# Software-pipelining the shared-expert FFN across token groups: a third PSUM pair for gate/up, double-buffered hidden rows, reordered table work

A Trainium2 kernel in raw Bass, reviewed for correctness before it was run.

## The reference

~~~python
import numpy as np
import jax
import jax.numpy as jnp
def _softmax(x, axis=-1):
    return jax.nn.softmax(x, axis=axis)
def _gelu(x):
    return jax.nn.gelu(x, approximate=True)
def _silu(x):
    return jax.nn.silu(x)
def _sigmoid(x):
    return jax.nn.sigmoid(x)
def _layernorm(x, axis=-1, eps=1e-05):
    m = jnp.mean(x, axis=axis, keepdims=True)
    v = jnp.var(x, axis=axis, keepdims=True)
    return (x - m) / jnp.sqrt(v + eps)
def _scatter_add(tgt, idx, src, axis=0):
    return tgt.at[idx].add(src)
def _segment_sum(src, seg, n):
    return jax.ops.segment_sum(src, seg, n)
kernel_name = 'mk_decoder_postln_d1_seqx_r8_6c7853'
def setup_inputs(seed: int=0):
    np.random.seed(seed)
    _w = jnp.asarray
    def _rec_inputs():
        import jax
        import jax.numpy as jnp
        _rk = jax.random.key(seed)
        x = 7.22e-05 + 1 * jax.random.normal(jax.random.fold_in(_rk, 1), (32, 64, 256), jnp.float32)
        _lenS = 64 - jax.random.randint(jax.random.fold_in(_rk, 7), (32,), 0, max(1, 64 // 4) + 1, jnp.int32)
        _lenS2 = 64 - jax.random.randint(jax.random.fold_in(_rk, 8), (32,), 0, max(1, 64 // 4) + 1, jnp.int32)
        _ctx_512P = jax.random.normal(jax.random.fold_in(_rk, 11), (32, 16, 64), jnp.float32)
        _ctx_512c = jax.random.dirichlet(jax.random.fold_in(_rk, 511), 0.3 * jnp.ones((16,), jnp.float32), (32, 64))
        _ctx_512t = jnp.einsum('bsk,bkd->bsd', _ctx_512c, _ctx_512P)
        _ctx_512t = _ctx_512t * jax.lax.rsqrt(jnp.mean(jnp.square(_ctx_512t)) + 1e-12) * 0.953939
        ctx_512 = -0.000514642 + 1.00011 * (_ctx_512t + 0.3 * jax.random.normal(jax.random.fold_in(_rk, 611), (32, 64, 64), jnp.float32))
        return (x, ctx_512)
    x, ctx_512 = _rec_inputs()
    def _L0_attn_setup():
        import jax, jax.numpy as jnp
        import numpy as np
        import math
        B, S, D, H = (4, 256, 256, 16)
        HD = D // H
        def _alibi_slopes(n_heads):
            return jnp.asarray([2.0 ** (-8.0 / n_heads * (h + 1)) for h in range(n_heads)], dtype=jnp.float32)
        key = jax.random.key(seed)
        ks = jax.random.split(key, 10)
        w = lambda k: jax.random.normal(k, (D, D), dtype=jnp.float32) * 0.02
        b = lambda k: jax.random.normal(k, (D,), dtype=jnp.float32) * 0.01
        return {'hidden_states': jax.random.normal(ks[0], (B, S, D), dtype=jnp.float32), 'Wq': w(ks[1]), 'bq': b(ks[2]), 'Wk': w(ks[3]), 'bk': b(ks[4]), 'Wv': w(ks[5]), 'bv': b(ks[6]), 'Wo': w(ks[7]), 'bo': b(ks[8]), 'alibi_slopes': _alibi_slopes(H)}
    _L0_attn_all = _L0_attn_setup()
    _L0_attn_in = {k: v for k, v in _L0_attn_all.items() if k in ('Wq', 'bq', 'Wk', 'bk', 'Wv', 'bv', 'Wo', 'bo', 'alibi_slopes')}
    del _L0_attn_all
    def _L0_xattn_setup():
        import jax, jax.numpy as jnp
        import numpy as np
        import math
        NUM_Q_HEADS = 32
        NUM_KV_HEADS = 8
        key = jax.random.key(seed)
        k1, k2, k3 = jax.random.split(key, 3)
        B, S, E = (2, 256, 256)
        kv_E = NUM_KV_HEADS * (E // NUM_Q_HEADS)
        q = jax.random.normal(k1, (B, S, E), dtype=jnp.float32)
        k = jax.random.normal(k2, (B, S, kv_E), dtype=jnp.float32)
        v = jax.random.normal(k3, (B, S, kv_E), dtype=jnp.float32)
        return {'q': q, 'k': k, 'v': v}
    _L0_xattn_all = _L0_xattn_setup()
    _L0_xattn_in = {k: v for k, v in _L0_xattn_all.items() if k in ()}
    del _L0_xattn_all
    def _L0_ffn_setup():
        import jax, jax.numpy as jnp
        import numpy as np
        HIDDEN = 256
        FFN = 176
        N_EXPERTS = 64
        TOP_K = 6
        N_SHARED = 2
        SHARED_FFN = FFN * N_SHARED
        ROUTED_SCALING = 1.0
        EPS = 1e-20
        def _moe_forward(x, gate_w, w_gate_up, w_down, ws_gate_up, ws_down):
            T = x.shape[0]
            logits = jnp.einsum('th,eh->te', x.astype(jnp.float32), gate_w.astype(jnp.float32))
            scores = jax.nn.softmax(logits, axis=-1)
            topk_w, topk_ids = jax.lax.top_k(scores, TOP_K)
            topk_w = topk_w / (jnp.sum(topk_w, axis=-1, keepdims=True) + EPS)
            topk_w = topk_w * ROUTED_SCALING
            comb = jnp.zeros((T, N_EXPERTS), dtype=x.dtype)
            comb = comb.at[jnp.arange(T)[:, None], topk_ids].add(topk_w.astype(x.dtype))
            gu = jnp.einsum('th,efh->tef', x, w_gate_up)
            g, u = (gu[..., :FFN], gu[..., FFN:])
            act = jax.nn.silu(g) * u
            act = act * comb[:, :, None]
            routed = jnp.einsum('tef,ehf->th', act, w_down)
            sgu = jnp.einsum('th,fh->tf', x, ws_gate_up)
            sg, su = (sgu[..., :SHARED_FFN], sgu[..., SHARED_FFN:])
            shared = jnp.einsum('tf,hf->th', jax.nn.silu(sg) * su, ws_down)
            return routed + shared
        key = jax.random.key(seed)
        k0, k1, k2, k3, k4, k5 = jax.random.split(key, 6)
        hidden_states = jax.random.normal(k0, (1, 32, HIDDEN), dtype=jnp.float32)
        gate_w = jax.random.normal(k1, (N_EXPERTS, HIDDEN), dtype=jnp.float32) * 0.05
        w_gate_up = jax.random.normal(k2, (N_EXPERTS, 2 * FFN, HIDDEN), dtype=jnp.float32) * 0.02
        w_down = jax.random.normal(k3, (N_EXPERTS, HIDDEN, FFN), dtype=jnp.float32) * 0.02
        ws_gate_up = jax.random.normal(k4, (2 * SHARED_FFN, HIDDEN), dtype=jnp.float32) * 0.02
        ws_down = jax.random.normal(k5, (HIDDEN, SHARED_FFN), dtype=jnp.float32) * 0.02
        return {'hidden_states': hidden_states, 'gate_w': gate_w, 'w_gate_up': w_gate_up, 'w_down': w_down, 'ws_gate_up': ws_gate_up, 'ws_down': ws_down}
    _L0_ffn_all = _L0_ffn_setup()
    _L0_ffn_in = {k: v for k, v in _L0_ffn_all.items() if k in ('gate_w', 'w_gate_up', 'w_down', 'ws_gate_up', 'ws_down')}
    del _L0_ffn_all
    return {'x': x, 'ctx_512': ctx_512, 'L0_attn_Wq': _L0_attn_in['Wq'], 'L0_attn_bq': _L0_attn_in['bq'], 'L0_attn_Wk': _L0_attn_in['Wk'], 'L0_attn_bk': _L0_attn_in['bk'], 'L0_attn_Wv': _L0_attn_in['Wv'], 'L0_attn_bv': _L0_attn_in['bv'], 'L0_attn_Wo': _L0_attn_in['Wo'], 'L0_attn_bo': _L0_attn_in['bo'], 'L0_attn_alibi_slopes': _L0_attn_in['alibi_slopes'], 'L0_ffn_gate_w': _L0_ffn_in['gate_w'], 'L0_ffn_w_gate_up': _L0_ffn_in['w_gate_up'], 'L0_ffn_w_down': _L0_ffn_in['w_down'], 'L0_ffn_ws_gate_up': _L0_ffn_in['ws_gate_up'], 'L0_ffn_ws_down': _L0_ffn_in['ws_down']}
def reference(x, ctx_512, L0_attn_Wq, L0_attn_bq, L0_attn_Wk, L0_attn_bk, L0_attn_Wv, L0_attn_bv, L0_attn_Wo, L0_attn_bo, L0_attn_alibi_slopes, L0_ffn_gate_w, L0_ffn_w_gate_up, L0_ffn_w_down, L0_ffn_ws_gate_up, L0_ffn_ws_down):
    import jax
    import jax.numpy as jnp
    def _L0_attn_ref(hidden_states, Wq, bq, Wk, bk, Wv, bv, Wo, bo, alibi_slopes):
        import jax, jax.numpy as jnp
        import numpy as np
        import math
        B, S, D, H = (4, 256, 256, 16)
        HD = D // H
        def _alibi_slopes(n_heads):
            return jnp.asarray([2.0 ** (-8.0 / n_heads * (h + 1)) for h in range(n_heads)], dtype=jnp.float32)
        Bn, t, _ = hidden_states.shape
        split = lambda x: x.reshape(Bn, t, H, HD).transpose(0, 2, 1, 3)
        q = split(hidden_states @ Wq.T + bq)
        k = split(hidden_states @ Wk.T + bk)
        v = split(hidden_states @ Wv.T + bv)
        scores = jnp.einsum('bhsd,bhtd->bhst', q, k)
        pos = jnp.arange(t)
        rel = (pos[None, :] - pos[:, None]).astype(scores.dtype)
        bias = alibi_slopes[:, None, None] * rel
        scores = (scores + bias[None]) / math.sqrt(HD)
        scores = 30.0 * jnp.tanh(scores / 30.0)
        causal = pos[:, None] >= pos[None, :]
        scores = jnp.where(causal[None, None], scores, -jnp.inf)
        probs = jax.nn.softmax(scores, axis=-1)
        ctx = jnp.einsum('bhst,bhtd->bhsd', probs, v)
        ctx = ctx.transpose(0, 2, 1, 3).reshape(Bn, t, D)
        return ctx @ Wo.T + bo
    def _L0_xattn_ref(q, k, v):
        import jax, jax.numpy as jnp
        import numpy as np
        import math
        NUM_Q_HEADS = 32
        NUM_KV_HEADS = 8
        B, S, E = q.shape
        H, KV = (NUM_Q_HEADS, NUM_KV_HEADS)
        D = E // H
        G = H // KV
        scale = math.sqrt(D)
        qh = q.reshape(B, S, KV, G, D).transpose(0, 2, 3, 1, 4)
        kh = k.reshape(B, S, KV, D).transpose(0, 2, 1, 3)
        vh = v.reshape(B, S, KV, D).transpose(0, 2, 1, 3)
        scores = jnp.einsum('bkgsd,bktd->bkgst', qh, kh) / scale
        weights = jax.nn.softmax(scores, axis=-1)
        out = jnp.einsum('bkgst,bktd->bkgsd', weights, vh)
        return out.transpose(0, 3, 1, 2, 4).reshape(B, S, E)
    def _L0_ffn_ref(hidden_states, gate_w, w_gate_up, w_down, ws_gate_up, ws_down):
        import jax, jax.numpy as jnp
        import numpy as np
        HIDDEN = 256
        FFN = 176
        N_EXPERTS = 64
        TOP_K = 6
        N_SHARED = 2
        SHARED_FFN = FFN * N_SHARED
        ROUTED_SCALING = 1.0
        EPS = 1e-20
        def _moe_forward(x, gate_w, w_gate_up, w_down, ws_gate_up, ws_down):
            T = x.shape[0]
            logits = jnp.einsum('th,eh->te', x.astype(jnp.float32), gate_w.astype(jnp.float32))
            scores = jax.nn.softmax(logits, axis=-1)
            topk_w, topk_ids = jax.lax.top_k(scores, TOP_K)
            topk_w = topk_w / (jnp.sum(topk_w, axis=-1, keepdims=True) + EPS)
            topk_w = topk_w * ROUTED_SCALING
            comb = jnp.zeros((T, N_EXPERTS), dtype=x.dtype)
            comb = comb.at[jnp.arange(T)[:, None], topk_ids].add(topk_w.astype(x.dtype))
            gu = jnp.einsum('th,efh->tef', x, w_gate_up)
            g, u = (gu[..., :FFN], gu[..., FFN:])
            act = jax.nn.silu(g) * u
            act = act * comb[:, :, None]
            routed = jnp.einsum('tef,ehf->th', act, w_down)
            sgu = jnp.einsum('th,fh->tf', x, ws_gate_up)
            sg, su = (sgu[..., :SHARED_FFN], sgu[..., SHARED_FFN:])
            shared = jnp.einsum('tf,hf->th', jax.nn.silu(sg) * su, ws_down)
            return routed + shared
        B, S, H = hidden_states.shape
        x = hidden_states.reshape(-1, H)
        out = _moe_forward(x, gate_w, w_gate_up, w_down, ws_gate_up, ws_down)
        return out.reshape(B, S, H)
    x = _layernorm(x + _L0_attn_ref(x, L0_attn_Wq, L0_attn_bq, L0_attn_Wk, L0_attn_bk, L0_attn_Wv, L0_attn_bv, L0_attn_Wo, L0_attn_bo, L0_attn_alibi_slopes), axis=-1)
    x = _layernorm(x + _L0_xattn_ref(x, ctx_512, ctx_512), axis=-1)
    x = _layernorm(x + _L0_ffn_ref(x, L0_ffn_gate_w, L0_ffn_w_gate_up, L0_ffn_w_down, L0_ffn_ws_gate_up, L0_ffn_ws_down), axis=-1)
    return x
_drawn_inputs = setup_inputs
def setup_inputs(seed=0):
    import zlib
    import numpy as np
    out = dict(_drawn_inputs(seed))
    spreads = {}
    factors = {'L0_attn_Wq': 8.0,
     'L0_attn_bq': 25.872,
     'L0_attn_Wk': 8.0,
     'L0_attn_bk': 64.0,
     'L0_attn_bv': 8.0,
     'L0_attn_bo': 6.3,
     'L0_attn_alibi_slopes': 7.555,
     'L0_ffn_gate_w': 8.0,
     'L0_ffn_w_gate_up': 8.0,
     'L0_ffn_w_down': 8.0,
     'L0_ffn_ws_gate_up': 2.846,
     'L0_ffn_ws_down': 2.844}
    for name, (base, spread) in spreads.items():
        noise = np.random.default_rng([zlib.crc32(name.encode()), seed]).standard_normal(out[name].shape)
        drawn = base * np.exp(spread * noise) if base else spread * noise
        out[name] = jnp.asarray(drawn.astype(out[name].dtype))
    for name, factor in factors.items():
        out[name] = (out[name] * factor).astype(out[name].dtype)
    return out
~~~

## The kernel before

This version passed the check below.

Parts that the change does not touch are left out, as marked.

~~~python
from contextlib import ExitStack
import concourse.bass as bass
from concourse import mybir
ALU = mybir.AluOpType
ACT = mybir.ActivationFunctionType
AX = mybir.AxisListType.X
F32 = mybir.dt.float32
I32 = mybir.dt.int32
U32 = mybir.dt.uint32
P = 128
D = 256
KC = D // P
B, S = 32, 64
T = B * S
NT = T // P
H, HD = 16, 16
XH, XD, KV = 32, 8, 8
XG = XH // KV
HC = XH // KC
NE, F, TOPK = 64, 176, 6
FH = F // 2
SF = 352
SFC = ((0, 128), (128, 128), (256, 96))
LN_EPS, TOP_EPS = 1e-5, 1e-20
CAP = 30.0
ROW = 272
C_TOK, C_W, C_E = D, D + 1, D + 1 + TOPK
REGION = T + P
PAD_ROW = NE * REGION
NB = 160
WS = 4
WGU, WDN = KC * 2 * F, 2 * D
W_SLOT = WGU + WDN
XS = 4
GROUP = 4
N512 = 512
def wait(eng, sem, value):
    if isinstance(value, int) and value <= 0:
        return
    eng.wait_ge(sem, value)
class Steps:
    def __init__(self, eng, sem, run, total, spare=None):
        self.eng, self.sem, self.base, self.total, self.n = eng, sem, run * total, total, 0
        self.spare = spare
    def then(self, instruction, alone=False):
        self.n += 1
        assert self.n <= self.total
# ... lines 48 to 51 left out
NEWTON = 3
GUESS = 0x5F3759DF
NEWTON_STEPS = 2 + 2 * NEWTON
# ... lines 55 to 61 left out
def decoder(nc, x, xT, ctxT, ctx, wqT, wkT, wvT, woT, bq, bk, bv, bo, slopes, gwT, wgu, wdn, wsgu, wsda, wsdb, out):
    with ExitStack() as stack:
        def sb(name, shape, dt=F32):
            return stack.enter_context(nc.sbuf_tensor(name, shape, dt))
        def sem(name):
            return stack.enter_context(nc.semaphore(name))
        rows_d = nc.dram_tensor("rows_d", [PAD_ROW + P, ROW], F32, kind="Internal").ap()
        acc_d = nc.dram_tensor("acc_d", [XS * (T + P), D], F32, kind="Internal").ap()
        tab_d = nc.dram_tensor("tab_d", [8, P], F32, kind="Internal").ap()
        tabi_d = nc.dram_tensor("tabi_d", [8, P], I32, kind="Internal").ap()
        ps = stack.enter_context(nc.psum_tensor("ps", [P, 8, N512], F32))
# ... lines 73 to 79 left out
        NV = NT * H * 2 * (HD + 1)
        reg_v = sb("reg_v", [P, NV])
        v_sb = reg_v[:, :].rearrange("p (i h b e) -> p i h b e", i=NT, h=H, b=2)
        XP = HC * S
        xprob = reg_v[:, 0:4 * XP].rearrange("p (r c n) -> p r c n", r=2, c=KC)
        x2T = reg_v[:, 4 * XP:4 * XP + KC * T].rearrange("p (c t) -> p c t", c=KC)
        NQ = 2 * KC * 8 * P
# ... lines 87 to 101 left out
        XK = KC * HC * P
        xkeys = [a[:, 0:XK].rearrange("p (c h t) -> p c h t", c=KC, h=HC) for a in (wring, reg_qk)]
        prob = sb("prob", [P, 2, H * S])
        bias = sb("bias", [P, H, S])
        cbuf = sb("cbuf", [P, 4 * D])
        ctxn, ctxnT = (cbuf[:, q * 2 * D:(q + 1) * 2 * D].rearrange("p (r n) -> p r n", r=2) for q in range(2))
        NXV = 2 * KV * 2 * (XD + 1)
        xvr = cbuf[:, 0:2 * NXV].rearrange("p (r b k n) -> p r b k n", r=2, b=2, k=KV)
        x1r = sb("x1r", [P, 2, D])
        x1T = sb("x1T", [P, 2, KC, P])
        xpT = prob
        xval = sb("xval", [P, B, KV, 2, XD + 1])
        NVR = 2 * H * (HD + 1)
        vbuf = sb("vbuf", [P, 2 * NVR])
        vr = vbuf[:, :].rearrange("p (r h n) -> p r h n", r=2, h=H)
        x2r = vbuf[:, 0:2 * D].rearrange("p (r n) -> p r n", r=2)
        x2Tr = vbuf[:, 2 * D:4 * D].rearrange("p (r c t) -> p r c t", r=2, c=KC)
        res = sb("res", [P, 2, D])
        wq_sb, wk_sb, wv_sb, wo_sb = (sb(n, [P, KC, D]) for n in ("wq_sb", "wk_sb", "wv_sb", "wo_sb"))
        bq_sb, bk_sb = sb("bq_sb", [P, KC]), sb("bk_sb", [P, KC])
        bv_sb, bo_sb = sb("bv_sb", [P, D]), sb("bo_sb", [P, D])
        sl_sb = sb("sl_sb", [P, H])
        gw_sb = sb("gw_sb", [P, KC, NE])
        wsgu_sb = sb("wsgu_sb", [P, KC, 2 * SF])
        wsd_sb = sb("wsd_sb", [P, 3, D])
        sgate = prob[:, 0, 0:2 * N512].rearrange("p (r n) -> p r n", r=2)
        shid = reg_v[:, 0:3 * N512].rearrange("p (f n) -> p f n", f=3)
        ident, ones, tri = sb("ident", [P, P]), sb("ones", [P, P]), sb("tri", [P, P])
        rel_i, rel, mask = sb("rel_i", [P, S], I32), sb("rel", [P, S]), sb("mask", [P, S])
        ei_i, ei, eo = sb("ei_i", [P, NE], I32), sb("ei", [P, NE]), sb("eo", [P, NE])
        bi_i, bi = sb("bi_i", [P, 2], I32), sb("bi", [P, 2])
        pad = sb("pad", [P, ROW])
        crec = sb("crec", [P, 2, 8, 2])
        xmax = sb("xmax", [P, KC, HC])
        xrec = sb("xrec", [P, XH])
        lstats, lmv, lrs = sb("lstats", [P, 6]), sb("lmv", [P, 2]), sb("lrs", [P, 1])
        ltmp, ltmpi, nblki, wsi = sb("ltmp", [P, 2]), sb("ltmpi", [P, 1], I32), sb("nblki", [P, NE], I32), sb("wsi", [P, 2], I32)
        logit, lmax, lnmax = sb("logit", [P, NE]), sb("lmax", [P, 1]), sb("lnmax", [P, 1])
        pexp, psum, prs, pr = sb("pexp", [P, NE]), sb("psum", [P, 1]), sb("prs", [P, 1]), sb("pr", [P, NE])
        top, topi, topf = sb("top", [P, 8]), sb("topi", [P, 8], U32), sb("topf", [P, 8])
        tsum, trec = sb("tsum", [P, 1]), sb("trec", [P, 1])
        hot = reg_q[:, 0:2 * TOPK * NE].rearrange("p (r k e) -> p r k e", r=2, k=TOPK)
        hpos = reg_q[:, 2 * TOPK * NE:3 * TOPK * NE].rearrange("p (k e) -> p k e", k=TOPK)
        xtmp = reg_q[:, 3 * TOPK * NE:3 * TOPK * NE + D]
        sel, pos, slotf = sb("sel", [P, 2, NE]), sb("pos", [P, NE]), sb("slotf", [P, TOPK])
        slot = sb("slot", [P, NT * 8], I32)
        off = sb("off", [P, NE])
        at_tables = 3 * TOPK * NE + D
        nblk, pre0, pre1, start, rowof, ge_end, ge_start, inb = (
            reg_q[:, at_tables + n * NE:at_tables + (n + 1) * NE] for n in range(8))
        pre = [pre0, pre1]
        cols, ns = sb("cols", [P, 8]), sb("ns", [P, 2])
        tcol, tcoli = x1r[0:8, 0, 0:P], x1r[0:8, 0, P:2 * P].bitcast(I32)
        tab = bias[0:1, :, :].rearrange("p h s -> p (h s)").bitcast(I32)
        offi, endi = (x1r[0:1, 1, n * NE:(n + 1) * NE].bitcast(I32) for n in range(2))
# ... lines 157 to 197 left out
        N_PADS = XS * (T + P) // P + 1 + NE // 2
        RA_N, RB_N, XN_N = 8, 3, 3
# ... lines 200 to 221 left out
        def _(sp):
# ... lines 223 to 226 left out
            for n in range(T // N512):
                sp.dma_start(xT_sb[:, :, n * N512:(n + 1) * N512], xT[:, :, n * N512:(n + 1) * N512]).then_inc(l_xT[n], 16)
            sp.dma_start(wv_sb[:], wvT).then_inc(l_wv, 16)
            sp.dma_start(bv_sb[:], bv.to_broadcast([P, D])).then_inc(l_wv, 16)
# ... lines 231 to 236 left out
            sp.dma_start(gw_sb[:], gwT).then_inc(l_late, 16)
            sp.dma_start(wsgu_sb[:], wsgu).then_inc(l_late, 16)
            sp.dma_start(wsd_sb[:, 0:2, :], wsda).then_inc(l_late, 16)
            sp.dma_start(wsd_sb[0:SFC[2][1], 2, :], wsdb).then_inc(l_late, 16)
            sp.wait_ge(dinit, 3)
            for j in range(XS * (T + P) // P):
# ... lines 243 to 246 left out
            def q_tile(i, r, n):
                wait(sp, sc_mm, i - 1)
                for h in range(8):
                    p = slice(HD * h, HD * (h + 1))
                    sp.dma_start(qdiag[p, r, :, h, :], qT[p, :, bass.ds(i * P, P)]).then_inc(qd_in[r], 16)
            for i in range(2):
                q_tile(i, i, 0)
            sp.wait_ge(qk_ev, 2 * KC * (T // N512))
            with sp.Fori(1, NT // 2) as g:
                for r in range(2):
# ... lines 257 to 278 left out
            with sp.Fori(0, NE // 2) as e:
                at_row = sp.value_load(offi[0:1, bass.ds(e, 1)], min_val=0, max_val=PAD_ROW)
                sp.dma_start(rows_d[bass.ds(at_row, P), :], pad[:]).then_inc(pads, 16)
            sp.wait_ge(tb_row, 2)
            sp.dma_start(tabi_d, tcoli).then_inc(tb_d, 16)
            sp.dma_start(tab_d, tcol).then_inc(tb_d, 16)
            sp.wait_ge(tb_d, 32)
            sp.dma_start(tab, tabi_d.rearrange("(o a) n -> o (a n)", o=1)).then_inc(tb_in, 16)
# ... lines 287 to 305 left out
            def acc_tile(i, q):
                wait(sp, f_sum, i - XS + 1)
                sp.dma_start(accl[:, q, :, :], acc_tiles[:, bass.ds(i * P, P), :].rearrange("a p d -> p a d")).then_inc(ac_in[q], 16)
            for i in range(XS):
# ... lines 310 to 314 left out
        def _(pool):
            g = nc.gpsimd
            g.memset(ident[:], 0.0).then_inc(c_pool, 1)
            g.memset(tri[:], 1.0).then_inc(c_pool, 1)
            g.memset(ones[:], 1.0).then_inc(const, 1)
# ... lines 320 to 346 left out
            pool.wait_ge(qk_ev, 2 * KC)
            pool.wait_ge(v_ev, 2 * GROUP)
            def key_tile(i, r):
                if not (isinstance(i, int) and i < 2):
# ... lines 351 to 365 left out
            def self_step(i, r):
                if isinstance(i, int) and i == 0:
                    pool.wait_ge(qk_ev, 2 * KC * (T // N512))
                    pool.wait_ge(v_ev, 2 * NT)
                if there(i, 2):
# ... lines 371 to 404 left out
            def add_block(n, q):
                pool.wait_ge(b_y, n * XS + q + 1)
                wait(pool, added[q], n * 16)
                pool.sem_inc(pool_waited, 1)
                g.indirect_dma_start(
# ... lines 410 to 419 left out
        def _(sc):
# ... lines 421 to 429 left out
            def self_step(i, r):
                if there(i, -1):
                    j = i - 1
                    sc.wait_ge(ctx_t, j + 1)
                    wait(sc, o_mm, j - 1)
                    a.activation(ctxnT[:, 1 - r, :].rearrange("p (q b s) -> p b q s", q=2, b=2),
                                 ps[:, 6, 0:D].rearrange("p (b q s) -> p b q s", b=2, q=2), ACT.Copy).then_inc(ctx_ev, 1)
                if there(i, 1):
# ... lines 438 to 441 left out
                    sc.wait_ge(tanhed, j + 1)
                    a.activation(prob[:, 1 - r, :], prob[:, 1 - r, :], ACT.Exp, scale=CAP).then_inc(exped, 1)
            tiles(sc, self_step, 1, 1)
            def cross_exp(i, r, c):
# ... lines 446 to 452 left out
            def cross_step(i, r):
# ... lines 454 to 463 left out
                if there(i, -1):
                    j = i - 1
                    sc.wait_ge(x2_done, j + 1)
                    a.activation(x_sb[:, bass.ds(j, 1), 0:D].rearrange("p i d -> p (i d)"), x2r[:, 1 - r, :],
                                 ACT.Copy).then_inc(x2r_out, 1)
                    sc.wait_ge(x2_t, j + 1)
                    wait(sc, lg_mm, j - 1)
                    a.activation(x2Tr[:, 1 - r, :, :].rearrange("p c t -> p (c t)"), xT_ps, ACT.Copy).then_inc(x2_ev, 1)
                    a.activation(x2T[:, :, bass.ds(j * P, P)], xT_ps.rearrange("p (c t) -> p c t", c=KC),
                                 ACT.Copy).then_inc(x2T_in, 1)
                if there(i, 1):
                    cross_exp(i + 1, 1 - r, 1)
                if there(i):
                    cross_evict(i, 1)
                if there(i, -1):
                    j = i - 1
                    sc.wait_ge(lg_max, j + 1)
                    a.activation(pexp[:], logit[:], ACT.Exp, bias=lnmax[:, 0:1], accum_out=psum[:]).then_inc(lg_exp, 1)
                if there(i, 3):
                    j = i + 3
                    sc.wait_ge(x1_done, j + 1)
                    wait(sc, x1_t, j - 1)
                    a.activation(x1r[:, 1 - r, :], x_sb[:, bass.ds(j, 1), 0:D].rearrange("p i d -> p (i d)"),
                                 ACT.Copy).then_inc(x1r_in, 1)
            tiles(sc, cross_step, 3, 2)
            with sc.Fori(0, T // N512) as n:
                for f in range(3):
                    m, q = SFC[f][1], f % 2
                    sc.wait_ge(sg_mm, n * 3 + (f + 1))
                    if f >= 2:
                        sc.wait_ge(sh_in, n * 3 + (f - 1))
                    a.activation(sgate[0:m, q, :], ps[0:m, 2 * q, :], ACT.Silu).then_inc(sg_act, 1)
            sc.wait_ge(tb_in, 32)
            sc.wait_ge(scat, 16 * TOPK * NT)
            sc.wait_ge(pads, 16 * N_PADS)
            sc.wait_ge(pool_pads, 16 * (NE // 2))
            sc.wait_ge(sc_mm, NT)
            def rows_in(b, q):
                at_row = sc.value_load(tab[0:1, bass.ds(b + 2 * P, 1)], min_val=0, max_val=PAD_ROW)
                if not (isinstance(b, int) and b < XS):
                    sc.wait_ge(b_t1, b - XS + 1)
                    sc.wait_ge(b_meta, (b - XS) * 3 + 3)
                sc.dma_start(xg[:, q, :], rows_d[bass.ds(at_row, P), :]).then_inc(xg_in[q], 16)
            for b in range(XS):
                rows_in(b, b)
            def block_step(b, r, q, first=False, more=True, rows=True):
                if not first:
                    sc.wait_ge(b_t2, b + 1)
                    wait(sc, b_dn, b)
                    a.activation(actT[0:FH, r, :], ps[0:FH, 4 + r, 0:2 * P], ACT.Copy).then_inc(b_actT, 1)
                if more:
                    sc.wait_ge(b_gu, b + 2)
                    wait(sc, b_act, b)
                    a.activation(gate[:, 1 - r, :], ps[:, 2 + (1 - r), 0:F], ACT.Silu).then_inc(b_silu, 1)
                if rows and not first:
                    rows_in(b + XS, q)
            def group(n, last=False):
                for q in range(XS):
                    block_step(n * XS + q, q % 2, q, more=not last or q + 1 < XS, rows=not last)
# ... lines 523 to 527 left out
            def out_tile(g, q):
                i = g * XS + q
                sc.wait_ge(f_stat, g * 2 + 2)
                wait(sc, stored[q], g * 16)
                a.activation(outr[:, q, :], ps[:, bank + q, 0:D], ACT.Identity,
                             bias=fnm[:, bass.ds(i, 1)], scale=frs[:, bass.ds(i, 1)]).then_inc(f_out, 1)
# ... lines 534 to 547 left out
        def _(pe):
            mm = pe.matmul
            pe.wait_ge(l_wqk, 64)
            for n in range(T // N512):
# ... lines 552 to 562 left out
                for j in range(GROUP):
                    i = n * GROUP + j
                    if n:
                        pe.wait_ge(v_ev, 2 * (i - GROUP) + 2)
                    for k in range(KC):
                        last = mm(ps[:, 4 + j, 0:D], xT_sb[:, k, i * P:(i + 1) * P], wv_sb[:, k, :],
# ... lines 569 to 574 left out
            def self_step(i, r):
                if there(i, 1):
                    j, q = i + 1, 1 - r
                    pe.wait_ge(qd_in[q], ((j - q) // 2 + 1) * 128 if isinstance(j, int) else (j - q) * 64 + 128)
                    pe.wait_ge(kr_in[q], ((j - q) // 2 + 1) * 16 if isinstance(j, int) else (j - q) * 8 + 16)
                    wait(pe, biased, j - 1)
                    for c in range(KC):
                        for b in range(2):
# ... lines 583 to 585 left out
                if there(i, -1):
                    j, q = i - 1, 1 - r
                    pe.wait_ge(ctx_n, j + 1)
                    wait(pe, ctx_ev, j)
                    for b in range(2):
                        last = pe.transpose(ps[:, 6, b * P:(b + 1) * P], ctxn[:, q, b * P:(b + 1) * P], ident[:])
                    last.then_inc(ctx_t, 1)
                if there(i):
                    pe.wait_ge(vr_in[r], ((i - r) // 2 + 1) * 16 if isinstance(i, int) else (i - r) * 8 + 16)
                    pe.wait_ge(masked, i + 1)
                    wait(pe, ctx_n, i - 1)
                    for h in range(H):
                        last = mm(ps[(h % 2) * S:(h % 2 + 1) * S, 4 + r, (h // 2) * 34:(h // 2 + 1) * 34],
# ... lines 599 to 602 left out
                if there(i, -1):
                    j, q = i - 1, 1 - r
                    pe.wait_ge(ctx_ev, j + 1)
                    wait(pe, o_res, j)
                    for q2 in range(2):
                        last = mm(ps[:, 7, 0:D], ctxnT[:, q, q2 * P:(q2 + 1) * P], wo_sb[:, q2, :],
# ... lines 609 to 634 left out
            def values(i, r, c):
                pe.wait_ge(xp_ev, i * KC + c + 1)
                if c == 0:
                    wait(pe, xc_free, i)
                    pe.wait_ge(xvr_in[r], ((i - r) // 2 + 1) * 16 if isinstance(i, int) else (i - r) * 8 + 16)
                for n in range(8):
# ... lines 641 to 647 left out
            def cross_step(i, r):
                if there(i, 1):
                    scores(i + 1, 1 - r, 0)
                if there(i, 2):
# ... lines 652 to 655 left out
                    else:
                        wait(pe, x1_ev, j)
                    for c in range(KC):
                        last = pe.transpose(xT_ps[:, c * P:(c + 1) * P], x1r[:, r, c * P:(c + 1) * P], ident[:])
# ... lines 660 to 662 left out
                if there(i, -2):
# ... lines 664 to 668 left out
                    mm(rk_ps[:, 0:NE], tri[:], sel[:, r, :], start=True, stop=True)
                    mm(rk_ps[:, NE:2 * NE], ones[:], sel[:, r, :], start=True, stop=True).then_inc(rk_mm, 1)
                if there(i, 1):
                    scores(i + 1, 1 - r, 1)
                if there(i, -1):
                    pe.wait_ge(x2_done, i)
                    if there(i, -2):
                        pe.wait_ge(rk_free, i - 1)
                    elif there(i, 2):
                        pe.wait_ge(x1_ev, i + 3)
                    for c in range(KC):
                        last = pe.transpose(xT_ps[:, c * P:(c + 1) * P], x2r[:, 1 - r, c * P:(c + 1) * P], ident[:])
                    last.then_inc(x2_t, 1)
                if there(i):
                    values(i, r, 0)
                    turn(i, r, 1)
                if there(i, -1):
                    pe.wait_ge(x2_ev, i)
                    pe.wait_ge(x2T_in, i)
                    for c in range(KC):
                        last = mm(lg_ps, x2Tr[:, 1 - r, c, :], gw_sb[:, c, :], start=(c == 0), stop=(c == KC - 1))
                    last.then_inc(lg_mm, 1)
                if there(i):
                    values(i, r, 1)
            tiles(pe, cross_step, 2, 2)
            pe.wait_ge(x2T_in, NT)
            pe.wait_ge(xs_sub, KC * NT)
            def shared_group(n):
                for f in range(3):
                    f0, m = SFC[f]
                    q = f % 2
                    if f >= 2:
                        pe.wait_ge(sh_in, n * 3 + (f - 1))
                    for u in range(2):
                        for k in range(KC):
                            last = mm(ps[0:m, 2 * q + u, :], wsgu_sb[:, k, u * SF + f0:u * SF + f0 + m],
                                      x2T[:, k, bass.ds(n * N512, N512)], start=(k == 0), stop=(k == KC - 1))
                    last.then_inc(sg_mm, 1)
                pe.wait_ge(sh_in, n * 3 + 3)
                for j in range(GROUP):
                    if j >= 2:
                        pe.wait_ge(sd_ev, n * GROUP + (j - 1))
                    for f in range(3):
                        m = SFC[f][1]
                        last = mm(ps[:, 4 + j % 2, 0:D], shid[0:m, f, j * P:(j + 1) * P], wsd_sb[0:m, f, :],
                                  start=(f == 0), stop=(f == 2))
                    last.then_inc(sd_mm, 1)
                pe.wait_ge(sd_ev, n * GROUP + 4)
            for n in range(2):
                shared_group(n)
            pe.wait_ge(tb_cols, 1)
            pe.transpose(ps[0:8, 7, 0:P], cols[:, 0:8], ident[:]).then_inc(tb_t, 1)
            with pe.Fori(2, T // N512) as n:
                shared_group(n)
            pe.wait_ge(tb_in, 32)
            pe.wait_ge(tb_row, 2)
            pe.sem_inc(b_dn, 1)
            def turn_rows(b, r, q, n):
                pe.wait_ge(xg_in[q], n * 16 + 16)
                for c in range(KC):
                    last = pe.transpose(ps[:, r, c * P:(c + 1) * P], xg[:, q, c * P:(c + 1) * P], ident[:])
                last.then_inc(b_t1, 1)
            def weights_at(b):
                return pe.value_load(tab[0:1, bass.ds(b + 4 * P, 1)], min_val=0, max_val=WS - 1)
            def gate_up(b, r, w_slot):
                pe.wait_ge(b_xgT, b + 1)
                for c in range(KC):
                    last = mm(ps[:, 2 + r, 0:2 * F], xgT[:, r, c * P:(c + 1) * P],
                              wring[:, bass.ds(w_slot * W_SLOT + c * 2 * F, 2 * F)], start=(c == 0), stop=(c == KC - 1))
                last.then_inc(b_gu, 1)
            def block_step(b, r, q, n, w_slot, ahead2=True, ahead1=True):
                next_slot = weights_at(b + 1) if ahead1 else None
                pe.wait_ge(b_act, b + 1)
                for c in range(2):
                    last = pe.transpose(ps[0:FH, 4 + r, c * P:(c + 1) * P], act[:, r, c * FH:(c + 1) * FH], ident[:])
                last.then_inc(b_t2, 1)
                if ahead2:
                    turn_rows(b + 2, r, (q + 2) % XS, n + (1 if q >= 2 else 0))
# ... lines 747 to 758 left out
            carried = pe.alloc_register("carried")
            def group(n, last=False):
                w_slot = pe.snap(carried, min_val=0, max_val=WS - 1)
                for q in range(XS):
# ... lines 763 to 771 left out
            def sum_tile(i, q, bank):
                pe.wait_ge(f_pair, i + 1)
                wait(pe, f_out, i - 2 * XS + 1)
                parts = [accl[:, q, a, :] for a in range(1, XS)] + [share[:, bass.ds(i, 1), :].rearrange("p i d -> p (i d)")]
                for a, part in enumerate(parts):
# ... lines 777 to 785 left out
        def _(ve):
            v = nc.vector
            v.memset(reg_q[:, 0:NQ], 0.0).then_inc(vinit, 1)
            v.memset(reg_v[:], 0.0).then_inc(vinit, 1)
            ve.wait_ge(vinit, 2)
            v.memset(v_sb[0:S, :, :, 0, HD:HD + 1], 1.0).then_inc(vinit, 1)
# ... lines 792 to 805 left out
            N_CON = con.n
# ... lines 807 to 816 left out
            def self_step(i, r):
                if there(i):
                    ve.wait_ge(exped, i + 1)
                    pv = prob[:, r, :].rearrange("p (h s) -> p h s", h=H)
                    v.tensor_tensor(pv, pv, mask[:].unsqueeze(1).to_broadcast([P, H, S]), ALU.mult).then_inc(masked, 1)
                if there(i, 1):
                    j, q = i + 1, 1 - r
                    ve.wait_ge(sc_mm, j + 1)
                    wait(ve, pv_mm, j - 1)
                    v.tensor_tensor(prob[:, q, :].rearrange("p (c n) -> p c n", c=KC), ps[:, 2 * q:2 * q + 2, :],
                                    bias[:].rearrange("p (c h) s -> p c (h s)", c=KC), ALU.add).then_inc(biased, 1)
                if there(i, -3):
                    j = i - 3
                    ve.wait_ge(ln_rs, j + 1)
                    v.tensor_scalar(x_sb[:, bass.ds(j, 1), 0:D].rearrange("p i d -> p (i d)"), res[:, 0, :],
                                    lmv[:, 0:1], lrs[:, 0:1], ALU.subtract, ALU.mult).then_inc(x1_done, 1)
                    ve.wait_ge(x1_done, j + 1)
                if there(i, -2):
# ... lines 835 to 844 left out
                if there(i):
                    ve.wait_ge(pv_mm, i + 1)
                    wait(ve, ctx_t, i - 1)
                    cp = ps[:, 4 + r, 0:8 * 34].rearrange("p (j b e) -> p j b e", j=8, b=2)
                    v.reciprocal(crec[:, r, :, :], cp[:, :, :, HD:HD + 1].rearrange("p j b e -> p j (b e)")).then_inc(ctx_rec, 1)
                    ve.wait_ge(ctx_rec, i + 1)
                    v.tensor_tensor(ctxn[:, r, :].rearrange("p (b j e) -> p j b e", b=2, j=8), cp[:, :, :, 0:HD],
                                    crec[:, r, :, :].unsqueeze(3).to_broadcast([P, 8, 2, HD]), ALU.mult).then_inc(ctx_n, 1)
                if isinstance(i, int) and i == NT - 1:
                    for q in range(2):
# ... lines 855 to 857 left out
            def softmax_in(i, r, c):
                ve.wait_ge(xs_mm, i * KC + c + 1)
                if not (isinstance(i, int) and i < 2):
                    ve.wait_ge(xp_t, (i - 2) * KC + c + 1)
                wait(ve, xs_sub, i * KC + (c - 1))
                s = ps[:, 2 * c:2 * c + 2, :].rearrange("p a (h t) -> p (a h) t", t=S)
                v.tensor_reduce(xmax[:, c, :], s, AX, ALU.max).then_inc(xs_max, 1)
# ... lines 865 to 867 left out
            def cross_step(i, r):
                if there(i, 1):
                    softmax_in(i + 1, 1 - r, 0)
                if there(i, -1):
                    j = i - 1
                    ve.wait_ge(ln_rs, j + (NT + 1))
                    wait(ve, x2_t, j - 1)
                    wait(ve, x2r_out, j - 1)
                    v.tensor_scalar(x2r[:, 1 - r, :], res[:, 1, :], lmv[:, 0:1], lrs[:, 0:1],
                                    ALU.subtract, ALU.mult).then_inc(x2_done, 1)
                    ve.wait_ge(x2_done, j + 1)
                if there(i, -2):
# ... lines 880 to 891 left out
                if there(i, -1):
                    j = i - 1
                    ve.wait_ge(lg_mm, j + 1)
                    wait(ve, lg_exp, j)
                    v.tensor_copy(logit[:], lg_ps).then_inc(lg_in, 1)
                    ve.wait_ge(lg_in, j + 1)
                    v.tensor_reduce(lmax[:], logit[:], AX, ALU.max).then_inc(lg_steps, 1)
                    ve.wait_ge(lg_steps, j + 1)
                    v.tensor_scalar(lnmax[:], lmax[:], -1.0, None, ALU.mult).then_inc(lg_max, 1)
                if there(i, -1):
                    j = i - 1
# ... lines 903 to 916 left out
                    v.tensor_scalar(x_sb[:, extra, C_W:C_W + TOPK].rearrange("p i d -> p (i d)"), top[:, 0:TOPK],
                                    trec[:, 0:1], None, ALU.mult).then_inc(row_in, 1)
                    ve.wait_ge(row_in, j + 1)
                    v.tensor_reduce(sel[:, 1 - r, :], hot[:, 1 - r, :, :].rearrange("p k e -> p e k"), AX,
                                    ALU.add).then_inc(sel_in, 1)
                if there(i):
# ... lines 923 to 927 left out
                    v.tensor_tensor(xtmp.rearrange("p (h e) -> p h e", h=XH), cx[:, :, 0:XD],
                                    xrec[:].unsqueeze(2).to_broadcast([P, XH, XD]), ALU.mult).then_inc(xc_free, 1)
                    ve.wait_ge(xc_free, i + 1)
                    st.then(v.tensor_tensor(res[:, 1, :], xtmp, row, ALU.add), alone=True)
# ... lines 932 to 945 left out
            def table_prefix():
# ... lines 947 to 951 left out
                return cur
            def table_ends(end):
                t.then(v.tensor_copy(endi, end[0:1, :]))
                t.then(v.tensor_scalar(lastf[:], end[0:1, NE - 1:NE], float(XS - 1), None, ALU.add))
                t.then(v.tensor_copy(lastg[:], lastf[:]))
                t.then(v.tensor_scalar(lastg[:], lastg[:], XS.bit_length() - 1, None, ALU.arith_shift_right))
                t.then(v.tensor_scalar(lastg[:], lastg[:], -1.0, None, ALU.add))
                t.then(v.tensor_tensor(start, end, nblk, ALU.subtract))
                t.then(v.scalar_tensor_tensor(rowof, start, float(-P), eo[:], ALU.mult, ALU.add))
            def table_column(end, c):
                bcol = bi[:, c:c + 1]
                t.then(v.tensor_scalar(ge_end, end, bcol, None, ALU.is_le))
                t.then(v.tensor_scalar(ge_start, start, bcol, None, ALU.is_le))
                t.then(v.tensor_tensor(inb, ge_start, ge_end, ALU.subtract))
                t.then(v.tensor_reduce(cols[:, c:c + 1], ge_end, AX, ALU.add))
                t.then(v.tensor_scalar(cols[:, c:c + 1], cols[:, c:c + 1], float(NE - 1), None, ALU.min))
                t.then(v.tensor_copy(wsi[:, c:c + 1], cols[:, c:c + 1]))
                t.then(v.tensor_scalar(wsi[:, c:c + 1], wsi[:, c:c + 1], WS - 1, None, ALU.bitwise_and))
                t.then(v.tensor_copy(cols[:, 4 + c:5 + c], wsi[:, c:c + 1]))
                t.then(v.tensor_scalar(cols[:, 6 + c:7 + c], cols[:, c:c + 1], 1.0, None, ALU.add))
                t.then(v.tensor_reduce(ns[:, c:c + 1], inb, AX, ALU.add))
                t.then(v.tensor_tensor(inb, inb, rowof, ALU.mult))
                t.then(v.tensor_reduce(cols[:, 2 + c:3 + c], inb, AX, ALU.add))
                t.then(v.tensor_scalar(w6[:, c:c + 1], bcol, float(P), float(-PAD_ROW), ALU.mult, ALU.add))
                t.then(v.scalar_tensor_tensor(cols[:, 2 + c:3 + c], w6[:, c:c + 1], ns[:, c:c + 1],
                                              cols[:, 2 + c:3 + c], ALU.mult, ALU.add))
                t.then(v.tensor_scalar(cols[:, 2 + c:3 + c], cols[:, 2 + c:3 + c], float(PAD_ROW), None, ALU.add))
            def table_out():
                ve.sem_inc(tb_cols, 1)
                ve.wait_ge(tb_t, 1)
                v.tensor_copy(tcol, ps[0:8, 7, 0:P]).then_inc(tb_row, 1)
                v.tensor_copy(tcoli, ps[0:8, 7, 0:P]).then_inc(tb_row, 1)
            ve.wait_ge(x2r_out, NT)
            def shared_product(n, f):
                m, q = SFC[f][1], f % 2
                ve.wait_ge(sg_act, n * 3 + (f + 1))
                v.tensor_tensor(shid[0:m, f, :], sgate[0:m, q, :], ps[0:m, 2 * q + 1, :], ALU.mult).then_inc(sh_in, 1)
            def shared_rows(n, j):
                ve.wait_ge(sd_mm, n * GROUP + (j + 1))
                v.tensor_tensor(share[:, bass.ds(n * GROUP + j, 1), :].rearrange("p i d -> p (i d)"),
                                ps[:, 4 + j % 2, 0:D],
                                x_sb[:, bass.ds(n * GROUP + j, 1), 0:D].rearrange("p i d -> p (i d)"),
                                ALU.add).then_inc(sd_ev, 1)
            table_counts()
            shared_product(0, 0)
            end = pre[table_prefix()]
            shared_product(0, 1)
            table_ends(end)
            shared_product(0, 2)
            for j in range(GROUP):
                shared_rows(0, j)
            for f in range(3):
                shared_product(1, f)
                if f < 2:
                    table_column(end, f)
            for j in range(GROUP):
                shared_rows(1, j)
            table_out()
            with ve.Fori(2, T // N512) as n:
                for f in range(3):
                    shared_product(n, f)
                for j in range(GROUP):
                    shared_rows(n, j)
            ve.wait_ge(tb_in, 32)
            def copy_rows(b, r):
                ready = ve.value_load(tab[0:1, bass.ds(b + 6 * P, 1)], min_val=1, max_val=NE)
                ve.wait_ge(w_ready, ready)
                ve.wait_ge(b_t1, b + 1)
                v.tensor_copy(xgT[:, r, :], ps[:, r, 0:D]).then_inc(b_xgT, 1)
            def multiply(b, r):
                ve.wait_ge(b_silu, b + 1)
                if not isinstance(b, int) or b >= 2:
                    ve.wait_ge(b_t2, b - 1)
                v.tensor_tensor(act[:, r, :], gate[:, r, :], ps[:, 2 + r, F:2 * F], ALU.mult).then_inc(b_act, 1)
            def block_step(b, r, q, n, ahead2=True, ahead1=True):
                if ahead2:
                    copy_rows(b + 2, r)
                ve.wait_ge(xg_in[q], n * 16 + 16)
                wait(ve, added[q], n * 16)
                v.tensor_scalar(toks[:, q:q + 1], xg[:, q, C_TOK:C_TOK + 1].bitcast(I32), float(q * (T + P)), None,
                                ALU.add).then_inc(b_meta, 1)
                v.scalar_tensor_tensor(w6[:], xg[:, q, C_E:C_E + TOPK], ebc[:, bass.ds(b, 1)],
                                       xg[:, q, C_W:C_W + TOPK], ALU.is_equal, ALU.mult).then_inc(b_meta, 1)
                ve.wait_ge(b_meta, b * 3 + 2)
                v.tensor_reduce(wcol[:, r:r + 1], w6[:], AX, ALU.add).then_inc(b_meta, 1)
                if ahead1:
                    multiply(b + 1, 1 - r)
                ve.wait_ge(b_meta, b * 3 + 3)
                ve.wait_ge(b_dn, b + 2)
                v.tensor_scalar(y_sb[:, q, :], ps[:, 6 + r, 0:D], wcol[:, r:r + 1], None, ALU.mult).then_inc(b_y, 1)
            copy_rows(0, 0)
            copy_rows(1, 1)
            multiply(0, 0)
            def group(n, last=False):
                for q in range(XS):
                    block_step(n * XS + q, q % 2, q, n, ahead2=not last or q + 2 < XS, ahead1=not last or q + 1 < XS)
# ... lines 1048 to 1051 left out
            def add_pair(i, q):
                ve.wait_ge(ac_in[q], (i - q) * (16 // XS) + 16)
                v.tensor_tensor(accl[:, q, 1, :], accl[:, q, 0, :], accl[:, q, 1, :], ALU.add).then_inc(f_pair, 1)
            def finish(g, q, bank, more=True):
                i = g * XS + q
                if more:
# ... lines 1058 to 1064 left out
                ve.wait_ge(f_aggr, i + 1)
            def finish_group(g, h, last=False):
                for q in range(XS):
                    finish(g, q, h * XS, more=not last or q + 2 < XS)
# ... lines 1069 to 1078 left out
                v.scalar_tensor_tensor(fnm[:, bass.ds(g * XS, XS)].unsqueeze(2), mean, -1.0, frsl[:].unsqueeze(2),
                                       ALU.mult, ALU.mult).then_inc(f_stat, 1)
                ve.wait_ge(f_stat, g * 2 + 2)
            for i in range(2):
# ... lines 1083 to 1088 left out
_INS = ["x", "xT", "ctxT", "ctx", "wqT", "wkT", "wvT", "woT", "bq", "bk", "bv", "bo", "slopes", "gwT", "wgu", "wdn",
        "wsgu", "wsda", "wsdb"]
def kernel(x, ctx_512, L0_attn_Wq, L0_attn_bq, L0_attn_Wk, L0_attn_bk, L0_attn_Wv, L0_attn_bv, L0_attn_Wo, L0_attn_bo,
# ... lines 1092 to 1118 left out
    for name in _INS:
        a = np.ascontiguousarray(laid[name])
        arrays[f"in_{name}"] = a
        args.append(nc.dram_tensor(f"in_{name}", a.shape, mybir.dt.from_np(a.dtype), kind="ExternalInput").ap())
    args.append(nc.dram_tensor("out_dram", (P, NT, D), F32, kind="ExternalOutput").ap())
# ... lines 1124 to 1127 left out
~~~

## The change

The shared expert runs over four groups of 512 tokens. The change overlaps one group's down projection with the next group's gate and up projections. Each of the three feature chunks gets its own PSUM pair (`SBANK = (0, 2, 6)`) and its own `sgate` slot, and `shid` gets two buffers alternating by group. TensorE and VectorE now run `shared_step`, which places the next group's chunk 0 before the current group's down projection and chunks 1 and 2 after it. The dispatch-table transpose moves from bank 7 to bank 4, since bank 7 now holds a projection.

~~~diff
--- before.py
+++ after.py
@@ -123,10 +123,11 @@
         sl_sb = sb("sl_sb", [P, H])
         gw_sb = sb("gw_sb", [P, KC, NE])
         wsgu_sb = sb("wsgu_sb", [P, KC, 2 * SF])
         wsd_sb = sb("wsd_sb", [P, 3, D])
-        sgate = prob[:, 0, 0:2 * N512].rearrange("p (r n) -> p r n", r=2)
-        shid = reg_v[:, 0:3 * N512].rearrange("p (f n) -> p f n", f=3)
+        sgate = prob[:, :, :].rearrange("p r n -> p (r n)")[:, 0:3 * N512].rearrange("p (f n) -> p f n", f=3)
+        shid = reg_v[:, 0:2 * 3 * N512].rearrange("p (r f n) -> p r f n", r=2, f=3)
+        SBANK = (0, 2, 6)
         ident, ones, tri = sb("ident", [P, P]), sb("ones", [P, P]), sb("tri", [P, P])
         rel_i, rel, mask = sb("rel_i", [P, S], I32), sb("rel", [P, S]), sb("mask", [P, S])
         ei_i, ei, eo = sb("ei_i", [P, NE], I32), sb("ei", [P, NE]), sb("eo", [P, NE])
         bi_i, bi = sb("bi_i", [P, 2], I32), sb("bi", [P, 2])
@@ -485,15 +486,17 @@
                     wait(sc, x1_t, j - 1)
                     a.activation(x1r[:, 1 - r, :], x_sb[:, bass.ds(j, 1), 0:D].rearrange("p i d -> p (i d)"),
                                  ACT.Copy).then_inc(x1r_in, 1)
             tiles(sc, cross_step, 3, 2)
-            with sc.Fori(0, T // N512) as n:
+            def shared_silu(n):
                 for f in range(3):
-                    m, q = SFC[f][1], f % 2
+                    m = SFC[f][1]
                     sc.wait_ge(sg_mm, n * 3 + (f + 1))
-                    if f >= 2:
-                        sc.wait_ge(sh_in, n * 3 + (f - 1))
-                    a.activation(sgate[0:m, q, :], ps[0:m, 2 * q, :], ACT.Silu).then_inc(sg_act, 1)
+                    wait(sc, sh_in, n * 3 + (f - 2))
+                    a.activation(sgate[0:m, f, :], ps[0:m, SBANK[f], :], ACT.Silu).then_inc(sg_act, 1)
+            shared_silu(0)
+            with sc.Fori(1, T // N512) as n:
+                shared_silu(n)
             sc.wait_ge(tb_in, 32)
             sc.wait_ge(scat, 16 * TOPK * NT)
             sc.wait_ge(pads, 16 * N_PADS)
             sc.wait_ge(pool_pads, 16 * (NE // 2))
@@ -692,35 +695,43 @@
                     values(i, r, 1)
             tiles(pe, cross_step, 2, 2)
             pe.wait_ge(x2T_in, NT)
             pe.wait_ge(xs_sub, KC * NT)
-            def shared_group(n):
-                for f in range(3):
-                    f0, m = SFC[f]
-                    q = f % 2
-                    if f >= 2:
-                        pe.wait_ge(sh_in, n * 3 + (f - 1))
-                    for u in range(2):
-                        for k in range(KC):
-                            last = mm(ps[0:m, 2 * q + u, :], wsgu_sb[:, k, u * SF + f0:u * SF + f0 + m],
-                                      x2T[:, k, bass.ds(n * N512, N512)], start=(k == 0), stop=(k == KC - 1))
-                    last.then_inc(sg_mm, 1)
+            def shared_up(n, f):
+                f0, m = SFC[f]
+                wait(pe, sh_in, n * 3 + (f - 2))
+                for u in range(2):
+                    for k in range(KC):
+                        last = mm(ps[0:m, SBANK[f] + u, :], wsgu_sb[:, k, u * SF + f0:u * SF + f0 + m],
+                                  x2T[:, k, bass.ds(n * N512, N512)], start=(k == 0), stop=(k == KC - 1))
+                last.then_inc(sg_mm, 1)
+            def shared_down(n, r):
                 pe.wait_ge(sh_in, n * 3 + 3)
                 for j in range(GROUP):
-                    if j >= 2:
-                        pe.wait_ge(sd_ev, n * GROUP + (j - 1))
+                    wait(pe, sd_ev, n * GROUP + (j - 1))
                     for f in range(3):
                         m = SFC[f][1]
-                        last = mm(ps[:, 4 + j % 2, 0:D], shid[0:m, f, j * P:(j + 1) * P], wsd_sb[0:m, f, :],
+                        last = mm(ps[:, 4 + j % 2, 0:D], shid[0:m, r, f, j * P:(j + 1) * P], wsd_sb[0:m, f, :],
                                   start=(f == 0), stop=(f == 2))
                     last.then_inc(sd_mm, 1)
-                pe.wait_ge(sd_ev, n * GROUP + 4)
-            for n in range(2):
-                shared_group(n)
+            def shared_step(n, r, more=True):
+                if more:
+                    shared_up(n + 1, 0)
+                shared_down(n, r)
+                if more:
+                    shared_up(n + 1, 1)
+                    shared_up(n + 1, 2)
+            for f in range(3):
+                shared_up(0, f)
+            shared_step(0, 0)
+            shared_step(1, 1)
             pe.wait_ge(tb_cols, 1)
-            pe.transpose(ps[0:8, 7, 0:P], cols[:, 0:8], ident[:]).then_inc(tb_t, 1)
-            with pe.Fori(2, T // N512) as n:
-                shared_group(n)
+            pe.wait_ge(sd_ev, 2 * GROUP)
+            pe.transpose(ps[0:8, 4, 0:P], cols[:, 0:8], ident[:]).then_inc(tb_t, 1)
+            pe.wait_ge(tb_row, 2)
+            shared_step(2, 0)
+            shared_step(3, 1, more=False)
+            pe.wait_ge(sd_ev, NT)
             pe.wait_ge(tb_in, 32)
             pe.wait_ge(tb_row, 2)
             pe.sem_inc(b_dn, 1)
             def turn_rows(b, r, q, n):
@@ -978,41 +989,43 @@
                 t.then(v.tensor_scalar(cols[:, 2 + c:3 + c], cols[:, 2 + c:3 + c], float(PAD_ROW), None, ALU.add))
             def table_out():
                 ve.sem_inc(tb_cols, 1)
                 ve.wait_ge(tb_t, 1)
-                v.tensor_copy(tcol, ps[0:8, 7, 0:P]).then_inc(tb_row, 1)
-                v.tensor_copy(tcoli, ps[0:8, 7, 0:P]).then_inc(tb_row, 1)
+                v.tensor_copy(tcol, ps[0:8, 4, 0:P]).then_inc(tb_row, 1)
+                v.tensor_copy(tcoli, ps[0:8, 4, 0:P]).then_inc(tb_row, 1)
             ve.wait_ge(x2r_out, NT)
             def shared_product(n, f):
-                m, q = SFC[f][1], f % 2
+                m, r = SFC[f][1], n % 2
+                wait(ve, sd_mm, (n - 1) * GROUP)
                 ve.wait_ge(sg_act, n * 3 + (f + 1))
-                v.tensor_tensor(shid[0:m, f, :], sgate[0:m, q, :], ps[0:m, 2 * q + 1, :], ALU.mult).then_inc(sh_in, 1)
+                v.tensor_tensor(shid[0:m, r, f, :], sgate[0:m, f, :], ps[0:m, SBANK[f] + 1, :], ALU.mult).then_inc(sh_in, 1)
             def shared_rows(n, j):
                 ve.wait_ge(sd_mm, n * GROUP + (j + 1))
                 v.tensor_tensor(share[:, bass.ds(n * GROUP + j, 1), :].rearrange("p i d -> p (i d)"),
                                 ps[:, 4 + j % 2, 0:D],
                                 x_sb[:, bass.ds(n * GROUP + j, 1), 0:D].rearrange("p i d -> p (i d)"),
                                 ALU.add).then_inc(sd_ev, 1)
+            def shared_step(n, more=True):
+                if more:
+                    shared_product(n + 1, 0)
+                for j in range(GROUP):
+                    shared_rows(n, j)
+                if more:
+                    for f in range(1, 3):
+                        shared_product(n + 1, f)
             table_counts()
             shared_product(0, 0)
             end = pre[table_prefix()]
             shared_product(0, 1)
             table_ends(end)
             shared_product(0, 2)
-            for j in range(GROUP):
-                shared_rows(0, j)
-            for f in range(3):
-                shared_product(1, f)
-                if f < 2:
-                    table_column(end, f)
-            for j in range(GROUP):
-                shared_rows(1, j)
+            table_column(end, 0)
+            shared_step(0)
+            table_column(end, 1)
+            shared_step(1)
             table_out()
-            with ve.Fori(2, T // N512) as n:
-                for f in range(3):
-                    shared_product(n, f)
-                for j in range(GROUP):
-                    shared_rows(n, j)
+            shared_step(2)
+            shared_step(3, more=False)
             ve.wait_ge(tb_in, 32)
             def copy_rows(b, r):
                 ready = ve.value_load(tab[0:1, bass.ds(b + 6 * P, 1)], min_val=1, max_val=NE)
                 ve.wait_ge(w_ready, ready)
~~~

## The check

The check is the build for the chip, then a run in the instruction-level simulator with its race detector on. The run must end, and the outputs must be finite and agree with the reference within bounds. The ways it can end:

A. it passes
B. a data race: two accesses to the same memory (SBUF, PSUM or DRAM) that nothing orders, a PSUM bank conflict among them
C. a semaphore race: a wait that different increments can meet, or an increment or clear that is not ordered with a wait and can change what the wait sees
D. deadlock or hang: instructions wait on each other for ever, whether the build finds the cycle, the simulator stops, or the run times out
E. NaN or inf turns up in an output or on the way
F. wrong values: finite, but they differ from the reference by more than the check allows
G. a read of memory that was never written or still holds another tile's data, or an access out of bounds
H. the build refuses the kernel: no space, an operand or instruction that the hardware rules do not allow, or a check of the builder such as low-precision accumulation
I. the chip stops the program with an error

## The review, before the run

**Entry into banks 6 and 7 (highest risk).** The old code wrote gate/up only to banks 0–3 at this point. It reached banks 4 and 5 after `sh_in`, and bank 7 after `tb_cols`. The new code issues `shared_up(0, 0)`, `shared_up(0, 1)` and `shared_up(0, 2)` at once. The guard `wait(pe, sh_in, n * 3 + (f - 2))` evaluates to -2, -1 and 0, so the helper emits no wait. Chunk 2 therefore writes `ps[0:96, 6, :]` and `ps[0:96, 7, :]` behind only `x2T_in >= NT` and `xs_sub >= KC * NT`.

The cross-attention results still pending at that moment:
- Scores fill banks 0–3 and are covered by `xs_sub`.
- Turned probabilities are evicted under `xp_ev`, which `values` waits for.
- `xT_ps` is read by ScalarE and covered by `x2T_in`.
- The value sums (`xc_free`) and `lg_ps` (`lg_in`) are read by VectorE before it raises the last `sel_in`. The last rank matmuls must wait for that, since they read `sel`.
- `rk_ps` for tile 15 is the last thing TensorE writes in `cross_step`. VectorE reads it after `rk_mm`, and `rk_free` reports that read.

Inside the loop the next transpose waits `pe.wait_ge(rk_free, i - 1)`, so `rk_ps` evidently shares a bank with `xT_ps`. After the loop nothing waits for `rk_free` to reach 16. `x2T_in` comes from ScalarE, and `xs_sub` for the last tile comes well before the rank read.

The definition of `rk_ps` is not shown. Scores take 0–3, a turn needs 1024 columns (two banks), value sums need 288 columns, and `xT_ps`/`lg_ps`/`rk_ps` need 256+64+128 = 448. A natural layout is turns in 4–5 with the other two in 6 and 7. Then chunk 2 overwrites all 512 columns of a bank that VectorE may still be reading. Eight matmuls into banks 0–3 come first and probably hide it in time, but they are not an ordering. The Trainium skill's PSUM page says the chip does not arbitrate such accesses. If `rk_ps` is in bank 4 or 5, `sh_in >= 3` covers it.

**Gate/up reuse in later groups.** For n ≥ 1 the wait `n*3+f-2` equals `(n-1)*3+f+1`, exactly the product that frees that pair. The product follows `sg_act`, so the Silu read is also finished. Safe.

**`sgate`.** Three slots of 512 fit in `prob` (2048 columns). ScalarE waits for the same count before overwriting. The old `xpT` readers are TensorE instructions ahead of `sg_mm`. Safe.

**`shid`.** 3072 columns stay below `x2T` at 4096. Parity n%2 is reused after `sd_mm >= (n-1)*4`, the end of `shared_down(n-2)`. The old `xprob` readers are finished. Safe.

**Down banks.** `sd_ev >= n*4+j-1` matches tile j-2 in the same bank, across group boundaries too. Safe.

**Table transpose.** `sd_ev >= 8` precedes the write of bank 4, and `tb_row >= 2` precedes `shared_step(2, 0)`. Both copies read bank 4. Safe.

**Order and counts.** VectorE product(n+1, 0) needs `up(n+1, 0)`, which TensorE issues before `shared_down(n)`. Products 1 and 2 follow the rows on both sides. `table_out` comes after product(2, 2), and TensorE has issued `up(2, 2)` before waiting for `tb_cols`. Totals stay at 12 for `sg_mm`, `sg_act` and `sh_in`, and 16 for `sd_mm` and `sd_ev`. No cycle found.

**Shapes and numerics.** The 96-row chunk is used consistently. Expressions such as `n*3 + (-2)` in a device loop match the existing `i * KC + (c - 1)`. The arithmetic is unchanged.

**Least trusted:** the first `shared_up(0, 2)` against the last tile's `rk_ps` read.

A 0.25, B 0.65, C 0.02, D 0.03, E 0.005, F 0.02, G 0.01, H 0.01, I 0.005
Forecast: B

## The result

The version failed with a data race.

~~~text
PsumBankConflict: PSUM bank conflict (core 0): PE WRITE(ps) and the earlier DVE READ(ps) both use PSUM bank 7, partitions 0-31, and nothing orders them: the earlier instruction is DVE instruction #651 and engine PE is only synchronized with DVE instructions through #649. Two engines may not access one 2048-byte PSUM bank within the same 32-partition quadrant at the same time, reads included and whether or not their bytes overlap (here partitions 0-127 on DVE and 0-95 on PE): the bank is one single-ported RAM per partition and the hardware does not arbitrate. On trn2 the NEFF runs to completion and NRT reports TRAINIUM_NC_ERROR_TYPE_PSUM_COLLISION (NRT_EXEC_COMPLETED_WITH_ERR, code 1004), a colliding read can return corrupted data and a colliding Activation or DVE write is mostly dropped; measured for every pairing of a PE write, an Activation read or write and a DVE read or write in one block, clean across quadrants and across banks. Order the two with a semaphore wait, or put them on different banks. (neuron-cc's scheduler fences such pairs, in a pass concourse does not run; Tile serializes the accesses to each PSUM bank.)
Prior Instruction I-5652 : DVE TensorTensor wait:S[rb_steps]>=46 out=[dt.float32@off_set:[[64, 128], [1, 64]]] in=[dt.float32@off_set:[[64, 128], [1, 64]], dt.float32@ps_set+3648:[[4096, 128], [1, 64]]] op=AluOpType.add  update:S[rk_free]++1
Current Instruction I-3792 :  PE Matmult out=[dt.float32@ps_set+3584:[[4096, 96], [1, 512]]] in=[dt.float32@reg_v_set+4096:[[8704, 128], [1, 512]], dt.float32@wsgu_sb_set+608:[[1408, 128], [1, 96]]] start_tensor_calc=True stop_tensor_calc=False tile_size=(128, 128) tile_position=(0, 0) 
~~~

## The repair

A later version passed the same check. Against the failing version:

~~~diff
--- before.py
+++ after.py
@@ -690,18 +690,20 @@
                     pe.wait_ge(x2T_in, i)
                     for c in range(KC):
                         last = mm(lg_ps, x2Tr[:, 1 - r, c, :], gw_sb[:, c, :], start=(c == 0), stop=(c == KC - 1))
                     last.then_inc(lg_mm, 1)
                 if there(i):
                     values(i, r, 1)
             tiles(pe, cross_step, 2, 2)
             pe.wait_ge(x2T_in, NT)
             pe.wait_ge(xs_sub, KC * NT)
+            pe.wait_ge(xc_free, NT)
+            pe.wait_ge(rk_free, NT)
             def shared_up(n, f):
                 f0, m = SFC[f]
                 wait(pe, sh_in, n * 3 + (f - 2))
                 for u in range(2):
                     for k in range(KC):
                         last = mm(ps[0:m, SBANK[f] + u, :], wsgu_sb[:, k, u * SF + f0:u * SF + f0 + m],
                                   x2T[:, k, bass.ds(n * N512, N512)], start=(k == 0), stop=(k == KC - 1))
                 last.then_inc(sg_mm, 1)
             def shared_down(n, r):
~~~

## Why

**The two instructions.** The PE write starts at `ps_set+3584`. Since 3584 is 7 × 512, that is column 0 of bank 7, with 96 partitions and 512 columns. Its weights start at `wsgu_sb_set+608`, and `u * SF + f0` gives 352 + 256 = 608 for u = 1, f = 2. Its moving operand starts at `reg_v_set+4096`, which is the start of `x2T` (4 × `XP`, `XP` = 16 × 64), so k = 0 and n = 0. This is the first up-projection matmul of `shared_up(0, 2)`, sent to bank 7 by `SBANK = (0, 2, 6)`.

The DVE read is an add of 64 columns from `ps_set+3648`, bank 7 column 64, into `off`, and it raises `rk_free`. This fits the read of `rk_ps[:, NE:2 * NE]`, the rank totals, with `rk_ps` starting at column 0 of bank 7. The definition of `rk_ps` is left out above.

**Why nothing orders them.** In `cross_step` on TensorE, the rank matmuls for tile i-2 are issued under `if there(i, -2):`. The only visible wait on `rk_free` is `pe.wait_ge(rk_free, i - 1)`, and it sits inside `if there(i, -1):`. Reading `there(i, k)` as "tile i+k exists", its last use is at i = 16, where it asks for 15. The rank matmuls of tile 15 follow at i = 17, and no later wait asks for a sixteenth `rk_free`.

After the loop the failing version has `pe.wait_ge(x2T_in, NT)` and `pe.wait_ge(xs_sub, KC * NT)`. ScalarE raises the last `x2T_in` at i = 16. VectorE raises the last `xs_sub` when it prepares the softmax of tile 15; the visible call for that tile, with c = 0, is at i = 14. Neither follows the last rank read.

Inside `shared_up(0, f)`, `wait(pe, sh_in, n * 3 + (f - 2))` asks for -2, -1 and 0, and `wait` returns without emitting anything for values of zero or less. PE therefore reaches bank 7 synchronized only through DVE instruction #649, while the read is #651.

**Why the earlier version passed.** It used only banks 0–3 for gate/up. Its first visible write to bank 7 in this phase was the table transpose, after `pe.wait_ge(tb_cols, 1)` and after `sh_in` and `sd_ev` waits on later VectorE work.

**The repair.** `pe.wait_ge(rk_free, NT)` orders the reported pair. The sixteenth `rk_free` is raised by the conflicting read itself, so the matmuls cannot start until that read has completed. This is a real ordering and not a silenced check.

`pe.wait_ge(xc_free, NT)` is not needed for the reported pair. By the visible order it is already implied: VectorE waits for `xc_free` at `i + 1` before adding the residual of tile i, raises `x2_done` for that tile in the next step, and TensorE waits `pe.wait_ge(x2_done, i)` up to i = 16. The repair with only the `rk_free` line was not run.

The two waits also delay the writes to banks 0–3, which were not reported. Placing the `rk_free` wait just before `shared_up(0, 2)` might recover some overlap; that is not run.

The `shid` double buffer, the third `sgate` slot, the table transpose into bank 4 and the reordered VectorE work are unchanged by the repair and passed with it.

**Not settled.** Which DVE instruction is #649 is not shown, nor is whether #650 also reads bank 7.

## On a chip

It can do harm on the chip: by the Trainium skill's PSUM page, a TensorE write and a VectorE read in one bank and quadrant are not arbitrated, so an overlap in time raises `PSUM_COLLISION` (status 1004) and can return wrong data to the read. A read that came wholly after the write would also add up-projection values into `off` on partitions 0–95. Ten matmuls precede the write in this phase, so an actual overlap may be rare; no timing on a chip is shown.

## The review in hindsight

The review was right in letter and place. The deciding step was evaluating the guard with numbers, "-2, -1 and 0, so the helper emits no wait", and then listing every earlier user of banks 6 and 7 and asking which semaphore reports its last access. That led to "After the loop nothing waits for `rk_free` to reach 16", which is the wait the repair adds.

The bank of `rk_ps` was left out above, so the review inferred it from column counts and kept a branch open: "If `rk_ps` is in bank 4 or 5, `sh_in >= 3` covers it." The message settles this with `ps_set+3648`, bank 7.

It also cleared the value sums, saying they are read before the last `sel_in`. The visible `x2_done` chain supports that, although the repair waits for `xc_free` as well.

## What to carry to other kernels

When a pipelining change sends a phase's first writes to a PSUM bank it used to reach later, list each other engine's last access to that bank in the phase before and find the wait that covers its final increment. A loop that waits for iteration i-1's release before reuse leaves the final release unwaited, so code after the loop that writes the same memory must wait for the full count, or for something ordered after that release. Evaluate steady-state guards for the first trip: a helper that skips values of zero or less gives no protection there. Matmuls that come first in program order do not order TensorE against another engine's read.
